# First layer norm's statistics buffering on the vector engine, in a hand-synchronised gated cross-attention and routed-expert kernel

A Trainium2 kernel in raw Bass, reviewed for correctness before it was run.

## The reference

~~~python
import numpy as np
import jax
import jax.numpy as jnp
def _softmax(x, axis=-1):
    return jax.nn.softmax(x, axis=axis)
def _gelu(x):
    return jax.nn.gelu(x, approximate=True)
def _silu(x):
    return jax.nn.silu(x)
def _sigmoid(x):
    return jax.nn.sigmoid(x)
def _layernorm(x, axis=-1, eps=1e-05):
    m = jnp.mean(x, axis=axis, keepdims=True)
    v = jnp.var(x, axis=axis, keepdims=True)
    return (x - m) / jnp.sqrt(v + eps)
def _scatter_add(tgt, idx, src, axis=0):
    return tgt.at[idx].add(src)
def _segment_sum(src, seg, n):
    return jax.ops.segment_sum(src, seg, n)
kernel_name = 'mk_flamingo_gated_d1_seqx_r8_c08eb0'
def setup_inputs(seed: int=0):
    np.random.seed(seed)
    _w = jnp.asarray
    def _rec_inputs():
        import jax
        import jax.numpy as jnp
        _rk = jax.random.key(seed)
        x = -0.0003929 + 0.9999 * jax.random.normal(jax.random.fold_in(_rk, 1), (64, 64, 128), jnp.float32)
        _lenS = 64 - jax.random.randint(jax.random.fold_in(_rk, 7), (64,), 0, max(1, 64 // 4) + 1, jnp.int32)
        _lenS2 = 64 - jax.random.randint(jax.random.fold_in(_rk, 8), (64,), 0, max(1, 64 // 4) + 1, jnp.int32)
        _ctx_512P = jax.random.normal(jax.random.fold_in(_rk, 11), (64, 16, 64), jnp.float32)
        _ctx_512c = jax.random.dirichlet(jax.random.fold_in(_rk, 511), 0.3 * jnp.ones((16,), jnp.float32), (64, 64))
        _ctx_512t = jnp.einsum('bsk,bkd->bsd', _ctx_512c, _ctx_512P)
        _ctx_512t = _ctx_512t * jax.lax.rsqrt(jnp.mean(jnp.square(_ctx_512t)) + 1e-12) * 0.953939
        ctx_512 = 4.13588e-05 + 0.999923 * (_ctx_512t + 0.3 * jax.random.normal(jax.random.fold_in(_rk, 611), (64, 64, 64), jnp.float32))
        _g = jax.random.normal(jax.random.fold_in(_rk, 9001), (2, 1), jnp.float32)
        _g = jnp.sign(_g) * jnp.maximum(jnp.abs(_g), 1.0) + (_g == 0) * 1.0
        g_xattn = _g[0]
        g_ffn = _g[1]
        return (x, ctx_512, g_xattn, g_ffn)
    x, ctx_512, g_xattn, g_ffn = _rec_inputs()
    def _L0_xattn_setup():
        import jax, jax.numpy as jnp
        import numpy as np
        B, LQ, LK = (8, 256, 256)
        QD, KD, VD = (128, 64, 64)
        key = jax.random.key(seed)
        ks = jax.random.split(key, 9)
        s = 0.02
        return {'query': jax.random.normal(ks[0], (B, LQ, QD), jnp.float32), 'key': jax.random.normal(ks[1], (B, LK, KD), jnp.float32), 'value': jax.random.normal(ks[2], (B, LK, VD), jnp.float32), 'Wq': jax.random.normal(ks[3], (QD, QD), jnp.float32) * s, 'bq': jnp.zeros((QD,), jnp.float32), 'Wk': jax.random.normal(ks[4], (KD, QD), jnp.float32) * s, 'bk': jnp.zeros((QD,), jnp.float32), 'Wv': jax.random.normal(ks[5], (VD, QD), jnp.float32) * s, 'bv': jnp.zeros((QD,), jnp.float32)}
    _L0_xattn_all = _L0_xattn_setup()
    _L0_xattn_in = {k: v for k, v in _L0_xattn_all.items() if k in ('Wq', 'bq', 'Wk', 'bk', 'Wv', 'bv')}
    del _L0_xattn_all
    def _L0_ffn_setup():
        import jax, jax.numpy as jnp
        import numpy as np
        B, S, H, FFN, E = (2, 256, 128, 512, 8)
        key = jax.random.key(seed)
        k0, k1, k2, k3 = jax.random.split(key, 4)
        return {'hidden_states': jax.random.normal(k0, (B, S, H), dtype=jnp.float32), 'Wr': jax.random.normal(k1, (H, E), dtype=jnp.float32) * 0.02, 'br': jnp.zeros((E,), dtype=jnp.float32), 'W1': jax.random.normal(k2, (E, H, FFN), dtype=jnp.float32) * 0.02, 'W2': jax.random.normal(k3, (E, FFN, H), dtype=jnp.float32) * 0.02}
    _L0_ffn_all = _L0_ffn_setup()
    _L0_ffn_in = {k: v for k, v in _L0_ffn_all.items() if k in ('Wr', 'br', 'W1', 'W2')}
    del _L0_ffn_all
    return {'x': x, 'ctx_512': ctx_512, 'g_xattn': g_xattn, 'g_ffn': g_ffn, 'L0_xattn_Wq': _L0_xattn_in['Wq'], 'L0_xattn_bq': _L0_xattn_in['bq'], 'L0_xattn_Wk': _L0_xattn_in['Wk'], 'L0_xattn_bk': _L0_xattn_in['bk'], 'L0_xattn_Wv': _L0_xattn_in['Wv'], 'L0_xattn_bv': _L0_xattn_in['bv'], 'L0_ffn_Wr': _L0_ffn_in['Wr'], 'L0_ffn_br': _L0_ffn_in['br'], 'L0_ffn_W1': _L0_ffn_in['W1'], 'L0_ffn_W2': _L0_ffn_in['W2']}
def reference(x, ctx_512, g_xattn, g_ffn, L0_xattn_Wq, L0_xattn_bq, L0_xattn_Wk, L0_xattn_bk, L0_xattn_Wv, L0_xattn_bv, L0_ffn_Wr, L0_ffn_br, L0_ffn_W1, L0_ffn_W2):
    import jax
    import jax.numpy as jnp
    def _L0_xattn_ref(query, key, value, Wq, bq, Wk, bk, Wv, bv):
        import jax, jax.numpy as jnp
        import numpy as np
        B, LQ, LK = (8, 256, 256)
        QD, KD, VD = (128, 64, 64)
        q = jnp.einsum('bld,de->ble', query, Wq) + bq
        k = jnp.einsum('bld,de->ble', key, Wk) + bk
        v = jnp.einsum('bld,de->ble', value, Wv) + bv
        scores = jnp.einsum('bqe,bke->bqk', q, k)
        attn = jax.nn.softmax(scores, axis=-1)
        out = jnp.einsum('bqk,bke->bqe', attn, v)
        return out
    def _L0_ffn_ref(hidden_states, Wr, br, W1, W2):
        import jax, jax.numpy as jnp
        import numpy as np
        B, S, H, FFN, E = (2, 256, 128, 512, 8)
        b, s, h = hidden_states.shape
        x = hidden_states.reshape(-1, h)
        route = jax.nn.sigmoid(x @ Wr + br)
        max_prob = jnp.max(route, axis=1, keepdims=True)
        max_ind = jnp.argmax(route, axis=1)
        out = jnp.zeros_like(x)
        n_experts = Wr.shape[1]
        for e in range(n_experts):
            mask = (max_ind == e)[:, None].astype(x.dtype)
            y = jax.nn.gelu(x @ W1[e], approximate=False) @ W2[e]
            out = out + mask * y
        out = out * max_prob
        return out.reshape(b, s, h)
    x = x + jnp.tanh(g_xattn[0]) * _L0_xattn_ref(_layernorm(x, axis=-1), ctx_512, ctx_512, L0_xattn_Wq, L0_xattn_bq, L0_xattn_Wk, L0_xattn_bk, L0_xattn_Wv, L0_xattn_bv)
    x = x + jnp.tanh(g_ffn[0]) * _L0_ffn_ref(_layernorm(x, axis=-1), L0_ffn_Wr, L0_ffn_br, L0_ffn_W1, L0_ffn_W2)
    return x
_drawn_inputs = setup_inputs
def setup_inputs(seed=0):
    import zlib
    import numpy as np
    out = dict(_drawn_inputs(seed))
    spreads = {'L0_xattn_bq': (0.0, 0.8),
     'L0_xattn_bk': (0.0, 0.8),
     'L0_xattn_bv': (0.0, 0.1),
     'L0_ffn_br': (0.0, 0.284)}
    factors = {'L0_xattn_Wq': 5.022, 'L0_xattn_Wk': 4.58}
    for name, (base, spread) in spreads.items():
        noise = np.random.default_rng([zlib.crc32(name.encode()), seed]).standard_normal(out[name].shape)
        drawn = base * np.exp(spread * noise) if base else spread * noise
        out[name] = jnp.asarray(drawn.astype(out[name].dtype))
    for name, factor in factors.items():
        out[name] = (out[name] * factor).astype(out[name].dtype)
    return out
~~~

## The kernel before

This version failed with a data race:

~~~text
RaceCondition: Single-core race (core 0)
WRITE(stats1) without proper synchronization with prior op READ(stats1) which is DVE instruction #9, but this WRITE is only synchronized with DVE instructions through #8.
Prior Instruction I-1083 : DVE BNStatsAggregate wait:S[bn1]>=1 out=[dt.float32@mv1_set:[[64, 128], [1, 2]]] in=[dt.float32@stats1_set:[[48, 128], [1, 6]]] 
Current Instruction I-1092 : DVE BNStats wait:S[x_in_rest]>=16 out=[dt.float32@stats1_set:[[48, 128], [1, 6]]] in=[dt.float32@x_all_set+1024:[[4096, 128], [1, 128]]] 
~~~

Parts that the change does not touch are left out, as marked.

~~~python
from contextlib import ExitStack
import concourse.bass as bass
from concourse import mybir
P = 128
F32 = mybir.dt.float32
BF16 = mybir.dt.bfloat16
I32 = mybir.dt.int32
ALU = mybir.AluOpType
ACT = mybir.ActivationFunctionType
AX = mybir.AxisListType
LN_EPS = 1e-5
GT = 4
CREDIT = 2
LEAD = 4
RING = 6
SHIFT, RSTD, SCALE, TOKEN, ROW = 128, 129, 130, 131, 132
def nth(g, last=None):
    if isinstance(g, int):
        g = max(g if last is None else min(g, last), -CREDIT)
    return g + 1 + CREDIT
def attention_moe(nc, x, ctx_in, g_xattn, g_ffn, Wq, bq, Wk, bk, Wv, bv, Wr, br, W1, W2, out):
    B, S, D = x.shape
    KD = ctx_in.shape[2]
    KA = KD + 1
    E, _, F = W1.shape
    N = B * S
    TILES = N // P
    NG = TILES // GT
    FC = F // P
    FFN_TILES = (N + E * (P - 1)) // P
    REGION = N + P
    SPARE = FFN_TILES - TILES
    TABLE = -(-(FFN_TILES + 1) // RING)
    TW = 8
    assert D == P and S == 64 and KD == 64 and GT * P == 512 and NG % 2 == 0 and NG > LEAD and F == 512
    assert (E - 1) * REGION // P < 256
    assert ROW == D + 4 and SPARE < E
    scratch = nc.dram_tensor("scratch", (E * REGION + SPARE * P, ROW), F32, kind="Internal").ap()
    x_tok = x.rearrange("b s d -> (b s) d").rearrange("(t p) d -> p t d", p=P)
    ctx_tok = ctx_in.rearrange("b s d -> (b s) d").rearrange("(t p) d -> p t d", p=P)
    out_tok = out.rearrange("b s d -> (b s) d")
    with ExitStack() as stack:
        def sb(name, shape, dt=F32):
            return stack.enter_context(nc.sbuf_tensor(name, shape, dt))
        def sem(name):
            return stack.enter_context(nc.semaphore(name))
        x_all = sb("x_all", [P, TILES * D])
        w1_sb = sb("w1_sb", [P, E * F])
        w2_sb = sb("w2_sb", [P, E * FC * D])
        wq_sb = sb("wq_sb", [P, D])
        wk_sb = sb("wk_sb", [KA, D])
        wv_sb = sb("wv_sb", [KA, D])
        wvg_sb = sb("wvg_sb", [KA, D + 1])
        bq_col = sb("bq_col", [P, 1])
        wr_sb = sb("wr_sb", [P, E])
        br_sb = sb("br_sb", [P, E])
        gates = sb("gates", [P, 2])
        tanh_gates = sb("tanh_gates", [P, 2])
        ident = sb("ident", [P, P])
        before = sb("before", [P, P], BF16)
        ones_b = sb("ones_b", [P, P], BF16)
        minus_half = sb("minus_half", [P, 2 * GT])
        first_row = sb("first_row", [P, P])
        region_part = sb("region_part", [P, GT, E], BF16)
        region_of = sb("region_of", [1, E])
        first_wins = sb("first_wins", [P, GT, E])
        wqT_sb = sb("wqT_sb", [P, D])
        wkT_sb = sb("wkT_sb", [P, KA])
        mv1 = sb("mv1", [P, TILES, 2])
        rows = sb("rows", [P, TILES, ROW])
        row_at = sb("row_at", [P, TILES], I32)
        wqk_sb = sb("wqk_sb", [P, KA])
        bqk_sb = sb("bqk_sb", [KA, 1])
        ctx_sb = [sb(f"ctx_{i}", [P, GT, KA]) for i in range(2)]
        stats1 = sb("stats1", [P, 2 * GT, 6])
        stats2 = sb("stats2", [P, GT, 6])
        mv2 = [sb(f"mv2_{i}", [P, GT, 2]) for i in range(2)]
        xn = [sb(f"xn_{i}", [P, GT, D]) for i in range(2)]
        xnT = [sb(f"xnT_{i}", [P, GT * P]) for i in range(2)]
        ctxT = [sb(f"ctxT_{i}", [KA, GT * P]) for i in range(2)]
        qT = [sb(f"qT_{i}", [KA, GT * P]) for i in range(2)]
        rowmax = sb("rowmax", [P, GT])
        shifted = [sb(f"shifted_{i}", [P, GT, S]) for i in range(2)]
        probs = [sb(f"probs_{i}", [P, GT, P]) for i in range(2)]
        probsT = [sb(f"probsT_{i}", [P, GT * P]) for i in range(2)]
        mixT = [sb(f"mixT_{i}", [KA, GT * P]) for i in range(2)]
        inv_sum = sb("inv_sum", [P, 2, GT // 2, 1])
        x2n = [sb(f"x2n_{i}", [P, GT, D]) for i in range(2)]
        x2nT = [sb(f"x2nT_{i}", [P, GT * P]) for i in range(2)]
        exp_neg = sb("exp_neg", [P, GT, E])
        one_plus = sb("one_plus", [P, GT, E])
        least = sb("least", [P, GT, 1])
        route_max = [sb(f"route_max_{i}", [P, GT, 1]) for i in range(2)]
        is_max = sb("is_max", [P, GT, E])
        rank_max = sb("rank_max", [P, GT, E])
        best = sb("best", [P, GT, 1])
        onehot = [sb(f"onehot_{i}", [P, GT, E], BF16) for i in range(2)]
        group_sum = sb("group_sum", [P, E])
        so_far = [sb(f"so_far_{i}", [P, E], BF16) for i in range(2)]
        place_of = sb("place_of", [P, GT, E])
        pad_rows = sb("pad_rows", [P, ROW])
        multiples = sb("multiples", [1, E, TILES])
        tile_no = sb("tile_no", [1, TABLE * TW, E])
        tile_row = sb("tile_row", [1, TABLE * TW])
        ones_e = sb("ones_e", [1, E])
        counts = sb("counts", [1, E])
        pad_at = sb("pad_at", [1, E], I32)
        full = sb("full", [1, E, TILES])
        n_tiles = sb("n_tiles", [1, E])
        end_tile = sb("end_tile", [1, E])
        passed = sb("passed", [1, TABLE * TW, E])
        passed_tiles = sb("passed_tiles", [1, TABLE * TW, E])
        expert = sb("expert", [1, TABLE * TW])
        first_tile = sb("first_tile", [1, TABLE * TW])
        row_raw = sb("row_raw", [1, TABLE * TW])
        tile_at = sb("tile_at", [1, TABLE * TW], I32)
        weights_at = sb("weights_at", [1, TABLE * TW], I32)
        tok = [sb(f"tok_{i}", [P, ROW]) for i in range(RING)]
        tokn = [sb(f"tokn_{i}", [P, D]) for i in range(2)]
        toknT = [sb(f"toknT_{i}", [P, P]) for i in range(2)]
        w1_now = [sb(f"w1_now_{i}", [P, F]) for i in range(2)]
        hT = [sb(f"hT_{i}", [P, F]) for i in range(2)]
        bank_xT = stack.enter_context(nc.psum_tensor("bank_xT", [P, 512], F32))
        bank_ctx = stack.enter_context(nc.psum_tensor("bank_ctx", [P, 512], F32))
        bank_q = stack.enter_context(nc.psum_tensor("bank_q", [P, 512], F32))
        bank_s = stack.enter_context(nc.psum_tensor("bank_s", [P, 512], F32))
        bank_p = stack.enter_context(nc.psum_tensor("bank_p", [P, 512], F32))
        bank_m = stack.enter_context(nc.psum_tensor("bank_m", [P, 512], F32))
        banks_o = stack.enter_context(nc.psum_tensor("banks_o", [P, 2, 512], F32))
        s_ps = bank_s[:, 0:GT * S].rearrange("p (t k) -> p t k", t=GT)
        lg_ps = bank_ctx[:, 0:GT * E].rearrange("p (t e) -> p t e", t=GT)
        pf_ps = bank_ctx[:, GT * E:2 * GT * E].rearrange("p (t e) -> p t e", t=GT)
        cnt_ps = bank_ctx[:, 0:E]
        o_ps = banks_o[:, :, 0:2 * (D + 1)].rearrange("p b (t c) -> p b t c", c=D + 1)
        wT_ps, wkT_ps = bank_p[:, 0:D], bank_p[:, D:D + KA]
        wqk_ps, bqk_ps = bank_m[:, 0:KA], bank_m[0:KA, KA:KA + 1]
        tT_ps = [bank_xT[:, 0:P], bank_ctx[:, 0:P]]
        h_ps = [bank_q, bank_p]
        y_ps = [banks_o[:, 0, 0:D], banks_o[:, 1, 0:D]]
        x_in = [sem("x_in0"), sem("x_in1"), sem("x_in_rest")]
        ctx_in_sem = [sem("ctx_in0"), sem("ctx_in1")]
        attn_w_in, route_w_in, expert_w_in = sem("attn_w_in"), sem("route_w_in"), sem("expert_w_in")
        zeroed, consts_ready, ids_ready, table_consts = (
            sem("zeroed"), sem("consts_ready"), sem("ids_ready"), sem("table_consts"))
        gates_ready, wv_ready = sem("gates_ready"), sem("wv_ready")
        wT_ready, wT_copied, folded, folded_copied = (
            sem("wT_ready"), sem("wT_copied"), sem("folded"), sem("folded_copied"))
        def stages(*names):
            return [sem(n) for n in names]
        by_dve = xn_ready, shifted_ready, x2_ready, ln2_stats, onehot_ready, placed = stages(
            "xn_ready", "shifted_ready", "x2_ready", "ln2_stats", "onehot_ready", "placed")
        by_act = x2n_ready, xnT_copied, ctxT_copied, qT_copied, probs_ready, probsT_copied, mixT_copied, x2nT_copied, \
            exp_ready = stages("x2n_ready", "xnT_copied", "ctxT_copied", "qT_copied", "probs_ready", "probsT_copied",
                               "mixT_copied", "x2nT_copied", "exp_ready")
        by_pe = xnT_done, ctxT_done, qT_done, scores_done, probsT_done, mix_done, attn_done, x2nT_done, \
            logits_done, prefix_done = stages("xnT_done", "ctxT_done", "qT_done", "scores_done", "probsT_done",
                                              "mix_done", "attn_done", "x2nT_done", "logits_done", "prefix_done")
        by_pool = rstd2_ready, scale_ready = stages("rstd2_ready", "scale_ready")
        ln1_stats, rstd1_ready = sem("ln1_stats"), sem("rstd1_ready")
        scattered = sem("scattered")
        bn1, bn2, max_done, sums_done, routing = (
            sem("bn1"), sem("bn2"), sem("max_done"), sem("sums_done"), sem("routing"))
        ROUTING = 8
        eps1, eps2, pow2 = sem("eps1"), sem("eps2"), sem("pow2")
        wait_over, spare_written = sem("wait_over"), sem("spare_written")
        counts_done, counts_copied, pad_at_ready, table_step, table_ready, pads_written = (
            sem("counts_done"), sem("counts_copied"), sem("pad_at_ready"), sem("table_step"),
            sem("table_ready"), sem("pads_written"))
        pads_ready = sem("pads_ready")
        tok_in = [sem(f"tok_in{i}") for i in range(RING)]
        tok_out = [sem(f"tok_out{i}") for i in range(RING)]
        ffn_dve = tokn_ready, toknT_copied, y_added = stages("tokn_ready", "toknT_copied", "y_added")
        ffn_pe = toknT_done, h_done, y_done = stages("toknT_done", "h_done", "y_done")
        gelu_done, w1_copied = sem("gelu_done"), sem("w1_copied")
        def steps(eng, body):
            for k in range(LEAD):
                body(k, k // 2, k % 2)
            with eng.Fori(LEAD // 2, NG // 2) as i:
                for u in (0, 1):
                    body(i * 2 + u, i, u)
            for k in range(NG, NG + 3):
                body(k, k // 2, k % 2)
        def live(k, lag):
            return not isinstance(k, int) or 0 <= k - lag < NG
        LOOPS = FFN_TILES // RING
        def tiles(eng, body, iteration=None, last=None):
            with eng.Fori(0, LOOPS) as i:
                if iteration:
                    iteration(i)
                for u in range(RING):
                    body(i * RING + u, i, u)
            if last:
                last()
            for j in range(LOOPS * RING, FFN_TILES):
                body(j, LOOPS, j % RING)
        def give_credit(eng, sems):
            for s in sems:
                eng.sem_inc(s, CREDIT)
        def wait_apart(eng, s, count):
            eng.wait_ge(s, count)
            eng.sem_inc(wait_over, 1)
        block = stack.enter_context(nc.Block())
        @block.sync
        def _(sp):
            def load_x(g0, g1, which):
                sp.dma_start(x_all[:, g0 * GT * D:g1 * GT * D].rearrange("p (t d) -> p t d", d=D),
                             x_tok[:, g0 * GT:g1 * GT, :]).then_inc(x_in[which], 16)
            def load_ctx(g, p):
                sp.dma_start(ctx_sb[p][:, :, 0:KD], ctx_tok[:, bass.ds(g * GT, GT), :]).then_inc(ctx_in_sem[p], 16)
            def load_expert(e):
                sp.dma_start(w1_sb[:, bass.ds(e * F, F)], W1.rearrange("e p f -> p e f")[:, bass.ds(e, 1), :]
                             .rearrange("p a f -> p (a f)")).then_inc(expert_w_in, 16)
                sp.dma_start(w2_sb[:, bass.ds(e * F, F)].rearrange("p (c d) -> p c d", d=D),
                             W2.rearrange("e (c p) d -> p (e c) d", p=P)[:, bass.ds(e * FC, FC), :]
                             ).then_inc(expert_w_in, 16)
            load_x(0, 1, 0)
            load_x(1, 2, 1)
            sp.dma_start(wq_sb[:], Wq).then_inc(attn_w_in, 16)
            sp.dma_start(wk_sb[0:KD, :], Wk).then_inc(attn_w_in, 16)
            sp.dma_start(wk_sb[KD:KA, :], bk.rearrange("(a d) -> a d", a=1)).then_inc(attn_w_in, 16)
# ... lines 221 to 247 left out
            sp.wait_ge(table_ready, 1)
            sp.wait_ge(scattered, 16 * TILES)
            sp.wait_ge(spare_written, 16)
            sp.wait_ge(pads_written, 16 * E)
# ... lines 252 to 269 left out
        def _(pool):
# ... lines 271 to 280 left out
            def rstd1(i):
                var = mv1[:, i * 2 * GT:(i + 1) * 2 * GT, 1:2]
                pool.wait_ge(ln1_stats, i + 1)
                nc.gpsimd.tensor_scalar(var, var, LN_EPS, None, ALU.add).then_inc(eps1, 1)
                pool.wait_ge(eps1, i + 1)
                nc.gpsimd.tensor_tensor(var, var, minus_half[:].unsqueeze(2), ALU.pow).then_inc(rstd1_ready, 1)
            rstd1(0)
            nc.gpsimd.memset(probs[0][:], 0.0)
            nc.gpsimd.memset(probs[1][:], 0.0).then_inc(consts_ready, 1)
            rstd1(1)
            pool.wait_ge(zeroed, 2)
            nc.gpsimd.affine_select(out=before[:], in_=before[:], compare_op=ALU.is_ge, fill=1.0, base=0,
                                    pattern=[[-1, P]], channel_multiplier=1)
            nc.gpsimd.affine_select(out=first_row[:], in_=first_row[:], compare_op=ALU.not_equal, fill=1.0, base=0,
                                    pattern=[[0, P]], channel_multiplier=1)
            nc.gpsimd.memset(ones_b[:], 1.0)
            nc.gpsimd.memset(so_far[0][:], 0.0)
            nc.gpsimd.iota(region_part[:], [[0, GT], [REGION // P, E]], base=0, channel_multiplier=0,
                           allow_small_or_imprecise_dtypes=True)
            nc.gpsimd.iota(first_wins[:], [[0, GT], [-1, E]], base=E, channel_multiplier=0,
                           allow_small_or_imprecise_dtypes=True).then_inc(consts_ready, 1)
            rstd1(2)
            nc.gpsimd.iota(rows[:, :, TOKEN:ROW].bitcast(I32), [[P, TILES]], base=0, channel_multiplier=1
                           ).then_inc(ids_ready, 1)
            nc.gpsimd.memset(pad_rows[:, 0:TOKEN], 0.0)
            nc.gpsimd.iota(pad_rows[:, TOKEN:ROW].bitcast(I32), [[0, 1]], base=N,
                           channel_multiplier=0).then_inc(pads_ready, 1)
            rstd1(3)
            nc.gpsimd.iota(multiples[:], [[0, E], [P, TILES]], base=0, channel_multiplier=0,
                           allow_small_or_imprecise_dtypes=True)
            nc.gpsimd.iota(tile_no[:], [[RING, TABLE], [1, TW], [0, E]], base=0, channel_multiplier=0,
                           allow_small_or_imprecise_dtypes=True)
            nc.gpsimd.iota(tile_row[:], [[RING * P, TABLE], [P, TW]], base=0, channel_multiplier=0,
                           allow_small_or_imprecise_dtypes=True)
            nc.gpsimd.iota(region_of[:], [[REGION, E]], base=0, channel_multiplier=0,
                           allow_small_or_imprecise_dtypes=True)
            nc.gpsimd.memset(ones_e[:], 1.0).then_inc(table_consts, 1)
            def norm2(g):
                mean, var = mv2[g % 2][:, :, 0:1], mv2[g % 2][:, :, 1:2]
                rstd = rows[:, g * GT:(g + 1) * GT, RSTD:SCALE]
                pool.wait_ge(ln2_stats, nth(g))
                nc.gpsimd.tensor_scalar(var, var, LN_EPS, None, ALU.add).then_inc(eps2, 1)
                nc.gpsimd.tensor_scalar(mean, mean, -1.0, None, ALU.mult)
                pool.wait_ge(eps2, g + 1)
                nc.gpsimd.tensor_tensor(rstd, var, minus_half[:, 0:GT].unsqueeze(2), ALU.pow).then_inc(pow2, 1)
                pool.wait_ge(pow2, g + 1)
                nc.gpsimd.tensor_tensor(rows[:, g * GT:(g + 1) * GT, SHIFT:RSTD], mean, rstd,
                                        ALU.mult).then_inc(rstd2_ready, 1)
            def scatter_rows(g):
                pool.wait_ge(placed, nth(g))
                nc.gpsimd.tensor_scalar(rows[:, g * GT:(g + 1) * GT, SCALE:TOKEN], route_max[g % 2][:],
                                        tanh_gates[:, 1:2], None, ALU.mult).then_inc(scale_ready, 1)
                pool.wait_ge(scale_ready, nth(g))
                for t in range(g * GT, (g + 1) * GT):
                    nc.gpsimd.indirect_dma_start(
                        out=scratch, out_offset=bass.IndirectOffsetOnAxis(ap=row_at[:, t:t + 1], axis=0),
                        in_=rows[:, t, :], in_offset=None).then_inc(scattered, 16)
            pool.wait_ge(ids_ready, 1)
            pool.wait_ge(gates_ready, 1)
            for g in range(NG + 1):
                if g < NG:
                    norm2(g)
                if g >= 1:
                    pool.wait_ge(rstd2_ready, nth(g - 1))
                    scatter_rows(g - 1)
            def scatter_tile(j, i, u):
                wait_apart(pool, y_added, nth(j))
                nc.gpsimd.indirect_dma_start(
                    out=out_tok, out_offset=bass.IndirectOffsetOnAxis(ap=tok[u][:, TOKEN:ROW].bitcast(I32), axis=0),
                    in_=tok[u][:, 0:D], in_offset=None, bounds_check=N - 1, oob_is_err=False).then_inc(tok_out[u], 16)
            tiles(pool, scatter_tile)
        @block.scalar
        def _(act):
            give_credit(act, by_act)
            act.sem_inc(gelu_done, CREDIT)
            act.wait_ge(attn_w_in, 16 * 8)
            nc.scalar.activation(tanh_gates[:], gates[:], ACT.Tanh).then_inc(gates_ready, 1)
            def body(k, i, u):
                def evacuate(dst, src, filled, freed, copied, g):
                    act.wait_ge(filled, nth(g))
                    act.wait_ge(freed, nth(g - 2))
                    nc.scalar.copy(dst, src).then_inc(copied, 1)
                v = 1 - u
                if live(k, 3):
                    act.wait_ge(rstd2_ready, nth(k - 3))
                    act.wait_ge(x2nT_done, nth(k - 5))
                    for t in range(GT):
                        def row(a, b):
                            return rows[:].rearrange("p t c -> p (t c)")[
                                :, bass.ds((k - 3) * (GT * ROW) + (t * ROW + a), b - a)]
                        last = nc.scalar.activation(x2n[v][:, t, :], row(0, D), ACT.Identity,
                                                    bias=row(SHIFT, RSTD), scale=row(RSTD, SCALE))
                    last.then_inc(x2n_ready, 1)
                if live(k, 1):
                    act.wait_ge(shifted_ready, nth(k - 1))
                    act.wait_ge(probsT_done, nth(k - 3))
                    nc.scalar.activation(probs[v][0:S, :, 0:S], shifted[v][0:S], ACT.Exp)
                    nc.scalar.activation(probs[v][S:P, :, S:P], shifted[v][S:P], ACT.Exp).then_inc(probs_ready, 1)
                if live(k, 0):
                    evacuate(ctxT[u][:], bank_ctx[0:KA, :], ctxT_done, scores_done, ctxT_copied, k)
                if live(k, 3):
                    evacuate(x2nT[v][:], bank_xT[:], x2nT_done, logits_done, x2nT_copied, k - 3)
                if live(k, 1):
                    evacuate(probsT[v][:], bank_p[:], probsT_done, mix_done, probsT_copied, k - 1)
                if live(k, 0):
                    evacuate(xnT[u][:], bank_xT[:], xnT_done, qT_done, xnT_copied, k)
                if live(k, 3):
                    act.wait_ge(logits_done, nth(k - 3))
                    act.wait_ge(onehot_ready, nth(k - 4))
                    nc.scalar.activation(exp_neg[:], lg_ps, ACT.Exp, scale=-1.0).then_inc(exp_ready, 1)
                if live(k, 1):
                    evacuate(mixT[v][:], bank_m[0:KA, :], mix_done, attn_done, mixT_copied, k - 1)
                if live(k, 0):
                    act.wait_ge(qT_done, nth(k))
                    act.wait_ge(scores_done, nth(k - 2))
                    nc.scalar.activation(qT[u][:], bank_q[0:KA, :], ACT.Identity,
                                         bias=bqk_sb[:, 0:1]).then_inc(qT_copied, 1)
            act.wait_ge(folded_copied, 2)
            steps(act, body)
            def gelu(j, i, u):
                act.wait_ge(h_done, nth(j))
                act.wait_ge(y_done, nth(j - 2))
                nc.scalar.activation(hT[u % 2][:], h_ps[u % 2][:], ACT.Gelu).then_inc(gelu_done, 1)
            tiles(act, gelu)
        @block.vector
        def _(dve):
            give_credit(dve, by_dve)
            give_credit(dve, ffn_dve)
            def fold_weights():
                dve.wait_ge(attn_w_in, 16 * 8)
                dve.wait_ge(gates_ready, 1)
                nc.vector.tensor_scalar(wvg_sb[:, 0:D], wv_sb[:], tanh_gates[0:KA, 0:1], None, ALU.mult)
                nc.vector.memset(wvg_sb[0:KD, D:D + 1], 0.0)
                nc.vector.memset(wvg_sb[KD:KA, D:D + 1], 1.0).then_inc(wv_ready, 1)
                dve.wait_ge(wT_ready, 1)
                nc.vector.tensor_copy(wqT_sb[:], wT_ps)
                nc.vector.tensor_copy(wkT_sb[:], wkT_ps).then_inc(wT_copied, 1)
                dve.wait_ge(folded, 1)
                nc.vector.tensor_copy(wqk_sb[:], wqk_ps).then_inc(folded_copied, 1)
                nc.vector.tensor_copy(bqk_sb[:], bqk_ps).then_inc(folded_copied, 1)
            def x_of(g, t):
                return x_all[:, bass.ds(g * (GT * D) + t * D, D)]
            def layer_stats1(i):
                for a in (0, 1) if i == 0 else (2,):
                    dve.wait_ge(x_in[a], 16)
                for t in range(2 * GT):
                    last = nc.vector.bn_stats(stats1[:, t, :], x_of(i * 2, t))
                last.then_inc(bn1, 1)
                dve.wait_ge(bn1, i + 1)
                for t in range(2 * GT):
                    last = nc.vector.bn_aggr(mv1[:, i * 2 * GT + t, :], stats1[:, t, :])
                last.then_inc(ln1_stats, 1)
            def normalise1(g, p):
                dve.wait_ge(rstd1_ready, g // 2 + 1 if isinstance(g, int) else NG // 2)
                dve.wait_ge(xnT_done, nth(g - 2))
                mv_flat = mv1[:].rearrange("p t c -> p (t c)")
                for t in range(GT):
                    def stat(c):
                        return mv_flat[:, bass.ds(g * (GT * 2) + (t * 2 + c), 1)]
                    last = nc.vector.tensor_scalar(xn[p][:, t, :], x_of(g, t), stat(0), stat(1),
                                                   ALU.subtract, ALU.mult)
                last.then_inc(xn_ready, 1)
            def softmax_shift(g, p):
                dve.wait_ge(scores_done, nth(g))
                nc.vector.tensor_reduce(rowmax[:], s_ps, AX.X, ALU.max).then_inc(max_done, 1)
                dve.wait_ge(max_done, g + 1)
                dve.wait_ge(probs_ready, nth(g - 2))
                nc.vector.tensor_tensor(shifted[p][:], s_ps, rowmax[:].unsqueeze(2).broadcast_to([P, GT, S]),
                                        ALU.subtract).then_inc(shifted_ready, 1)
            def residual1(g, p):
                def x2_of(t):
                    return rows[:].rearrange("p t c -> p (t c)")[:, bass.ds(g * (GT * ROW) + t * ROW, D)]
                dve.wait_ge(attn_done, nth(g))
                nc.vector.reciprocal(inv_sum[:], o_ps[:, :, :, D:D + 1]).then_inc(sums_done, 1)
                dve.wait_ge(sums_done, g + 1)
                for t in range(GT):
                    last = nc.vector.scalar_tensor_tensor(
                        out=x2_of(t), in0=o_ps[:, t // 2, t % 2, 0:D],
                        scalar=inv_sum[:, t // 2, t % 2, :], in1=x_of(g, t), op0=ALU.mult, op1=ALU.add)
                last.then_inc(x2_ready, 1)
                wait_apart(dve, x2_ready, nth(g))
                for t in range(GT):
                    last = nc.vector.bn_stats(stats2[:, t, :], x2_of(t))
                last.then_inc(bn2, 1)
                wait_apart(dve, bn2, g + 1)
                wait_apart(dve, rstd2_ready, nth(g - 2))
                for t in range(GT):
                    last = nc.vector.bn_aggr(mv2[p][:, t, :], stats2[:, t, :])
                last.then_inc(ln2_stats, 1)
            def choose(g, p):
                def link(ins, n):
                    ins.then_inc(routing, 1)
                    dve.wait_ge(routing, g * ROUTING + n)
                wide = [P, GT, E]
                dve.wait_ge(exp_ready, nth(g))
                link(nc.vector.tensor_scalar(one_plus[:], exp_neg[:], 1.0, None, ALU.add), 1)
                link(nc.vector.tensor_reduce(least[:], one_plus[:], AX.X, ALU.min), 2)
                link(nc.vector.tensor_tensor(is_max[:], one_plus[:], least[:].broadcast_to(wide), ALU.is_equal), 3)
                link(nc.vector.tensor_tensor(rank_max[:], is_max[:], first_wins[:], ALU.mult), 4)
                link(nc.vector.tensor_reduce(best[:], rank_max[:], AX.X, ALU.max), 5)
                dve.wait_ge(prefix_done, nth(g - 1))
                link(nc.vector.tensor_tensor(onehot[p][:], rank_max[:], best[:].broadcast_to(wide), ALU.is_equal), 6)
                link(nc.vector.tensor_reduce(group_sum[:], onehot[p][:].rearrange("p t e -> p e t"), AX.X, ALU.add), 7)
                nc.vector.tensor_tensor(so_far[1 - p][:], so_far[p][:], group_sum[:], ALU.add).then_inc(onehot_ready, 1)
                dve.wait_ge(scale_ready, nth(g - 2))
                nc.vector.reciprocal(route_max[p][:], least[:])
            def place_rows(g, p):
                dve.wait_ge(prefix_done, nth(g))
                nc.vector.tensor_tensor(place_of[:], pf_ps, onehot[p][:], ALU.mult).then_inc(routing, 1)
                dve.wait_ge(routing, g * ROUTING + 8)
                with nc.allow_low_precision(reason="whole numbers below 2**24 are exact"):
                    nc.vector.tensor_reduce(row_at[:, bass.ds(g * GT, GT)], place_of[:], AX.X, ALU.add
                                            ).then_inc(placed, 1)
            def body(k, i, u):
                v = 1 - u
                if live(k, 1):
                    softmax_shift(k - 1, v)
                if live(k, 0):
                    normalise1(k, u)
                if isinstance(k, int) and k + 2 < NG // 2:
                    layer_stats1(k + 2)
                if live(k, 2):
                    residual1(k - 2, u)
                if live(k, 3):
                    choose(k - 3, v)
                    place_rows(k - 3, v)
            layer_stats1(0)
            layer_stats1(1)
            fold_weights()
            dve.wait_ge(consts_ready, 3)
            steps(dve, body)
            table = [0]
            def link(ins):
                table[0] += 1
                ins.then_inc(table_step, 1)
                dve.wait_ge(table_step, table[0])
            deep = [1, TABLE * TW, E]
            dve.wait_ge(table_consts, 1)
            dve.wait_ge(counts_done, 1)
            link(nc.vector.tensor_copy(counts[:], cnt_ps[0:1, :]))
            nc.vector.tensor_tensor(pad_at[:], counts[:], region_of[:], ALU.add).then_inc(pad_at_ready, 1)
            link(nc.vector.tensor_tensor(full[:], counts[:].unsqueeze(2).broadcast_to([1, E, TILES]), multiples[:],
                                         ALU.is_gt))
            link(nc.vector.tensor_reduce(n_tiles[:], full[:], AX.X, ALU.add))
            link(nc.vector.tensor_tensor_scan(end_tile[:], ones_e[:], n_tiles[:], 0.0, ALU.mult, ALU.add))
            link(nc.vector.tensor_tensor(passed[:], end_tile[:].unsqueeze(1).broadcast_to(deep), tile_no[:], ALU.is_le))
            link(nc.vector.tensor_reduce(expert[:], passed[:], AX.X, ALU.add))
            link(nc.vector.tensor_tensor(passed_tiles[:], passed[:], n_tiles[:].unsqueeze(1).broadcast_to(deep), ALU.mult))
            link(nc.vector.tensor_reduce(first_tile[:], passed_tiles[:], AX.X, ALU.add))
            nc.vector.tensor_scalar(weights_at[:], expert[:], float(E - 1), float(F), ALU.min, ALU.mult)
            link(nc.vector.scalar_tensor_tensor(out=row_raw[:], in0=expert[:], scalar=float(REGION), in1=tile_row[:],
                                                op0=ALU.mult, op1=ALU.add))
            nc.vector.scalar_tensor_tensor(out=tile_at[:], in0=first_tile[:], scalar=float(-P), in1=row_raw[:],
                                           op0=ALU.mult, op1=ALU.add).then_inc(table_ready, 1)
            def normalise_tile(j, i, u):
                dve.wait_ge(tok_in[u], i * 16 + 16)
                dve.wait_ge(toknT_done, nth(j - 2))
                nc.vector.tensor_scalar(tokn[u % 2][:], tok[u][:, 0:D], tok[u][:, RSTD:SCALE], tok[u][:, SHIFT:RSTD],
                                        ALU.mult, ALU.add).then_inc(tokn_ready, 1)
            def copy_transposed(j, u):
                dve.wait_ge(toknT_done, nth(j))
                dve.wait_ge(h_done, nth(j - 2))
                nc.vector.tensor_copy(toknT[u % 2][:], tT_ps[u % 2]).then_inc(toknT_copied, 1)
            def copy_w1(u, at):
                nc.vector.tensor_copy(w1_now[u % 2][:], w1_sb[:, bass.ds(at, F)]).then_inc(w1_copied, 1)
            def residual2(j, u):
                dve.wait_ge(y_done, nth(j))
                nc.vector.scalar_tensor_tensor(out=tok[u][:, 0:D], in0=y_ps[u % 2], scalar=tok[u][:, SCALE:TOKEN],
                                               in1=tok[u][:, 0:D], op0=ALU.mult, op1=ALU.add).then_inc(y_added, 1)
            w_regs = [dve.alloc_register(f"wd{m}") for m in range(TW)]
            w_at = []
            def experts_of(i):
                dve.reg_load(w_regs, weights_at[0:1, bass.ds(i * TW, TW)])
                w_at[:] = [dve.snap(r, min_val=0, max_val=(E - 1) * F) for r in w_regs]
            dve.wait_ge(table_ready, 1)
            dve.wait_ge(expert_w_in, 16 * 2 * E)
            experts_of(0)
            copy_w1(0, w_at[0])
            copy_w1(1, w_at[1])
            normalise_tile(0, 0, 0)
            normalise_tile(1, 0, 1)
            copy_transposed(0, 0)
            copy_transposed(1, 1)
            normalise_tile(2, 0, 2)
            def tile(j, i, u):
                if not isinstance(j, int) or j + 2 < FFN_TILES:
                    copy_transposed(j + 2, u + 2)
                    copy_w1(u + 2, w_at[u + 2])
                if not isinstance(j, int) or j + 3 < FFN_TILES:
                    normalise_tile(j + 3, i + (u + 3) // RING, (u + 3) % RING)
                residual2(j, u)
            tiles(dve, tile, iteration=experts_of, last=lambda: experts_of(LOOPS))
        @block.tensor
        def _(pe):
            give_credit(pe, by_pe)
            give_credit(pe, ffn_pe)
# ... lines 577 to 701 left out
_INS = ["x", "ctx_512", "g_xattn", "g_ffn", "L0_xattn_Wq", "L0_xattn_bq", "L0_xattn_Wk", "L0_xattn_bk",
        "L0_xattn_Wv", "L0_xattn_bv", "L0_ffn_Wr", "L0_ffn_br", "L0_ffn_W1", "L0_ffn_W2"]
def kernel(**inputs):
# ... lines 705 to 710 left out
    for name in _INS:
        a = _np.ascontiguousarray(inputs[name])
        arrays[f"in_{name}_dram"] = a
        args.append(nc.dram_tensor(f"in_{name}_dram", a.shape, _mybir.dt.from_np(a.dtype), kind="ExternalInput").ap())
    shape = _np.shape(inputs["x"])
    args.append(nc.dram_tensor("out_0_dram", shape, _mybir.dt.float32, kind="ExternalOutput").ap())
# ... lines 717 to 720 left out
~~~

## The change

The first layer norm is computed in four batches of two token groups. For each batch DVE runs `bn_stats` and `bn_aggr`, and GPSIMD turns the variance into a reciprocal standard deviation in place. The change gives every one of the 32 token tiles its own six-value slot in `stats1`, indexed like `mv1`. Statistics of a later batch then never share bytes with an earlier one, so DVE needs no extra wait between batches.

~~~diff
--- before.py
+++ after.py
@@ -71,9 +71,9 @@
         row_at = sb("row_at", [P, TILES], I32)
         wqk_sb = sb("wqk_sb", [P, KA])
         bqk_sb = sb("bqk_sb", [KA, 1])
         ctx_sb = [sb(f"ctx_{i}", [P, GT, KA]) for i in range(2)]
-        stats1 = sb("stats1", [P, 2 * GT, 6])
+        stats1 = sb("stats1", [P, TILES, 6])
         stats2 = sb("stats2", [P, GT, 6])
         mv2 = [sb(f"mv2_{i}", [P, GT, 2]) for i in range(2)]
         xn = [sb(f"xn_{i}", [P, GT, D]) for i in range(2)]
         xnT = [sb(f"xnT_{i}", [P, GT * P]) for i in range(2)]
@@ -423,13 +423,13 @@
             def layer_stats1(i):
                 for a in (0, 1) if i == 0 else (2,):
                     dve.wait_ge(x_in[a], 16)
                 for t in range(2 * GT):
-                    last = nc.vector.bn_stats(stats1[:, t, :], x_of(i * 2, t))
+                    last = nc.vector.bn_stats(stats1[:, i * 2 * GT + t, :], x_of(i * 2, t))
                 last.then_inc(bn1, 1)
                 dve.wait_ge(bn1, i + 1)
                 for t in range(2 * GT):
-                    last = nc.vector.bn_aggr(mv1[:, i * 2 * GT + t, :], stats1[:, t, :])
+                    last = nc.vector.bn_aggr(mv1[:, i * 2 * GT + t, :], stats1[:, i * 2 * GT + t, :])
                 last.then_inc(ln1_stats, 1)
             def normalise1(g, p):
                 dve.wait_ge(rstd1_ready, g // 2 + 1 if isinstance(g, int) else NG // 2)
                 dve.wait_ge(xnT_done, nth(g - 2))
~~~

## The check

The check is the build for the chip, then a run in the instruction-level simulator with its race detector on. The run must end, and the outputs must be finite and agree with the reference within bounds. The ways it can end:

A. it passes
B. a data race: two accesses to the same memory (SBUF, PSUM or DRAM) that nothing orders, a PSUM bank conflict among them
C. a semaphore race: a wait that different increments can meet, or an increment or clear that is not ordered with a wait and can change what the wait sees
D. deadlock or hang: instructions wait on each other for ever, whether the build finds the cycle, the simulator stops, or the run times out
E. NaN or inf turns up in an output or on the way
F. wrong values: finite, but they differ from the reference by more than the check allows
G. a read of memory that was never written or still holds another tile's data, or an access out of bounds
H. the build refuses the kernel: no space, an operand or instruction that the hardware rules do not allow, or a check of the builder such as low-precision accumulation
I. the chip stops the program with an error

## The review, before the run

Sizes: N = 4096, TILES = 32, GT = 4, NG = 8, FFN_TILES = 39, LOOPS = 6.

**stats1, the changed buffer.** The reported race was batch 1's `bn_stats` overwriting slot 0, which batch 0's `bn_aggr` (DVE #9) read. DVE had waited only on `bn1`, which covers #1 to #8.
- `layer_stats1` runs for i = 0 and 1 before `steps`, then for i = 2 and 3 through `k + 2 < NG // 2` at k = 0 and 1. All are Python integers.
- Slots `i * 2 * GT + t` are 0–7, 8–15, 16–23 and 24–31. This fits `[P, TILES, 6]`, and each slot is written once.
- No WAR or WAW hazard remains. The only hazard is RAW, ordered by `dve.wait_ge(bn1, i + 1)`; `bn1` has one increment per batch, all from DVE.
- The buffer is 768 bytes per partition, up from 192. The listed SBUF tensors total well under the roughly 208 KiB usable in the Trainium skill's SBUF page.

**mv1.** `bn_aggr` writes disjoint slots. `rstd1(i)` waits `ln1_stats >= i + 1`, then orders its two in-place steps with `eps1`. `normalise1` waits `rstd1_ready` at 1, 1, 2, 2 for k = 0..3 and at 4 in the loop. That covers the pool write and, through it, the DVE means.

**Progress.** Pool's `rstd1(1)` precedes the last visible `consts_ready` increment, but DVE finishes batch 1 before `wait_ge(consts_ready, 3)`. Batches 2 and 3 come at k = 0 and 1, before the loop needs `rstd1_ready >= 4`. `norm2(0)` follows `rstd1(3)`, and DVE does not wait on real `rstd2_ready` work until `residual1(2)`. No cycle is visible.

**Other DVE scratch that is reused**, since the earlier run stopped before reaching it:
- `stats2`: `wait_apart(dve, x2_ready, nth(g))` follows the previous group's `bn_aggr` in DVE order, so it covers that read.
- `mv2`: two buffers, guarded by `rstd2_ready` at g-2.
- `rowmax`, `inv_sum`: `scores_done(g)` and `attn_done(g)` must follow `shifted_ready(g-1)` and `x2_ready(g-1)`, because `bank_s` and `banks_o` are single. Those PE lines are not shown.
- `xn`, `shifted`: guarded by `xnT_done` and `probs_ready` at g-2.
- `one_plus`, `is_max`, `rank_max`, `best`, `group_sum`: each `link` waits on its own instruction. `least` is read by the `route_max` reciprocal, which precedes the eighth routing step that DVE also waits for.
- `place_of`: the next group's first `link` lies between its last read and its rewrite.
- `onehot`, `so_far`: `prefix_done(g-1)` is waited for before either is overwritten. `route_max` is guarded by `scale_ready(g-2)`.
- `weights_at`: DVE waits on `table_ready` before the register load.
- `w1_now`: `copy_w1` for tile j+2 follows the `h_done(j)` wait. `tokn` and `toknT` wait on `toknT_done` and `h_done` two tiles back.

**Counts.** `steps` covers k = 0..3, 4..7 and 8..10; every lagged group 0..7 is visited once. `routing` gets exactly eight increments per group. The tail `experts_of(6)` reads columns 48–55 of 56, and `w_at[u + 2]` reaches index 7 of 8.

**Pool and ACT.** `norm2` orders its in-place steps with `eps2` and `pow2`. The scatter waits on `rstd2_ready` and `scale_ready`. The `exp_neg` overwrite waits on `onehot_ready(g-1)`. `probs` zeroing reaches ACT through DVE's `consts_ready` wait and `shifted_ready`.

**rows.** The TOKEN iota and DVE's `residual1(0)` are unordered, but they touch different bytes (column 131 against 0–127). The earlier report shows conflicts judged by access pattern: neighbouring `stats1` slots written without waits were not flagged.

**Numerics.** The arithmetic is unchanged. `bn_aggr` gives the population variance that `jnp.var` uses, and the slot-to-tile mapping agrees with `mv1`.

**Least trusted.** The PE body and part of the SP and pool preambles are hidden, and the failing run ended before attention began. A second unordered same-engine reuse or bank overlap there would surface only now. Nothing visible points to one.

A 0.75, B 0.12, C 0.03, D 0.03, E 0.01, F 0.03, G 0.01, H 0.01, I 0.01

Forecast: A

## The result

The version passed the check.

## Why

The earlier run settles the cause. Its report names DVE instruction #9, a `BNStatsAggregate` that reads slot 0 of `stats1`, and a later `BNStats` that writes slot 0 from `x_all` at element 1024. That offset is 2 × 4 × 128, the first tile of group 2, so the writer is the first instruction of batch 1. DVE issues its instructions in order, yet the only wait in force on DVE's own work, `dve.wait_ge(bn1, i + 1)` with i = 0, covered #1 to #8. The last of the aggregates #9 to #16 signals `ln1_stats`, and the DVE code waits for that semaphore nowhere.

**The reused slots are gone.** With `stats1[:, i * 2 * GT + t, :]` the four batches take slots 0–7, 8–15, 16–23 and 24–31 of `[P, TILES, 6]`. Every slot is written once, so no write can meet an older read. The version before is this one with the old indexing, and it raced; this one passed. Slips that would have spoiled it (not run):
- The new index with the old shape would address past slot 7 from batch 1 on.
- The new index in `bn_stats` only would make later batches aggregate batch 0's statistics, giving finite but wrong means and variances.

**The write-then-read inside a batch stays ordered.** The last `bn_stats` of a batch increments `bn1`, and the wait for i + 1 stands before the first `bn_aggr`. The old report, "synchronized with DVE instructions through #8", shows that this wait is credited with all eight writes of batch 0. Dropping it would leave a same-engine read unordered after its write.

**mv1 was already laid out per tile.** GPSIMD rewrites the variance in place after `pool.wait_ge(ln1_stats, i + 1)`, with `eps1` between its two steps. `normalise1` waits for `rstd1_ready` at 1, 1, 2, 2 in trips 0 to 3 and at 4 in the loop. A fixed count of 1 here would not by itself show that group 2's variance is already a reciprocal deviation (not run).

**Progress.** `layer_stats1(2)` and `layer_stats1(3)` run in trips 0 and 1, before any wait on `rstd1_ready` above 2. Moving them behind the first wait for 4 would stop DVE on work that only DVE can start (not run).

**The code after the old stop point.** The earlier run ended before attention, so only this pass speaks for the later reuse of `stats2`, `mv2`, `rowmax`, the routing scratch and the six-deep `tok` ring. The visible waits explain much of the DVE side, for example `wait_apart(dve, x2_ready, nth(g))` before `stats2` is rewritten.

**Not settled.** The PE waits that protect the PSUM banks are among the lines left out; the pass shows the whole holds, not which line does it. A wait by DVE on `ln1_stats` between batches might have cured the race as well, with the small buffer (not run). The run does not show that a slot for every tile was necessary.

## On a chip

No run on a chip is shown. By the code, `Exp`, `Tanh` and `Gelu` go through ScalarE's tables, which the Trainium skill's page "ScalarE: Activation LUTs" describes as piecewise cubic fits with an error budget per function, so the closeness of the chip's outputs to the reference is open. Nothing shown says how exactly the simulator models those tables.

## The review in hindsight

The forecast was right. The deciding step was to expand the slot index over all four batches, "0–7, 8–15, 16–23 and 24–31", and to conclude that each slot is written once, which leaves only the write-then-read that `bn1` orders. Matching the report's #9 and #8 to the aggregate and to the `bn1` wait tied the change to the actual race.

Going on to the DVE buffers that the stopped run never reached was also sound, since one race report says nothing about later code. For `rowmax` and `inv_sum` the review said openly that the PE lines its argument used were not shown. DVE's own waits, on `bn1` in `layer_stats1(3)` and on `x2_ready` in each `residual1`, cover the old reads of both as well.

One argument was weaker than it reads. For `rows` the review accepted an unordered iota and `residual1(0)` because they touch different bytes, which is right, and took the unflagged neighbouring `stats1` slots as evidence that conflicts are judged by access pattern. Those slots are contiguous six-element runs, and a detector that compared only address ranges would separate them too. The iota's column 131 is strided across all 32 rows and interleaves with the columns 0–127 that DVE writes, so the old report did not prove the point. The passing run is consistent with the conclusion, though a wait in the lines left out might also order the two.

## What to carry to other kernels

When one engine reuses a scratch buffer, check that some wait covers the last reader of the old contents, not only the last writer: here `bn1` covered the eight writes and none of the reads, although all ran in order on DVE. If the cure is a private slot per use, expand the index over every trip, compare it with the new shape, and check that writer and reader use the same index. A private slot removes only the overwrite hazard; a wait or an explicit drain must still stand between the write and the read, since the Trainium skill's page "VectorE: DVE Perf Modes" reports stale reads between two consecutive DVE ops with no semaphore between them.
